# A change to a kernel

A Trainium2 kernel in raw Bass. Each change is traced through the code before it is run; then its result is given, and at the end why.

## The inputs

From the reference program:

~~~python
kernel_name = 'mk_conv_preact_d2_conv_nchw384_r4_25cd39'
_drawn_inputs = setup_inputs
def setup_inputs(seed: int=0):
    np.random.seed(seed)
    _w = jnp.asarray
    def _rec_inputs():
        import jax
        import jax.numpy as jnp
        _gk = jax.random.key(seed)
        x = -0.0002221 + 1 * jax.random.normal(jax.random.fold_in(_gk, 1), (16, 96, 16, 16), jnp.float32)
        return x
    x = _rec_inputs()
    def _L0_conv_setup():
        import jax, jax.numpy as jnp
        import numpy as np
        from jax import lax
        NUM_HEADS = 8
        EPS = 1e-12
        def _l2norm(t):
            n = jnp.sqrt(jnp.sum(t * t, axis=-1, keepdims=True))
            return t / jnp.maximum(n, EPS)
        key = jax.random.key(seed)
        k1, k2, k3, k4 = jax.random.split(key, 4)
        b, c, h, w = (16, 96, 16, 16)
        x = jax.random.normal(k1, (b, c, h, w), dtype=jnp.float32)
        w_qkv = jax.random.normal(k2, (3 * c, c), dtype=jnp.float32) * (1.0 / np.sqrt(c))
        w_dw = jax.random.normal(k3, (3 * c, 1, 3, 3), dtype=jnp.float32) * (1.0 / 3.0)
        w_proj = jax.random.normal(k4, (c, c), dtype=jnp.float32) * (1.0 / np.sqrt(c))
        temperature = jnp.ones((1, NUM_HEADS, 1, 1), dtype=jnp.float32)
        return {'x': x, 'w_qkv': w_qkv, 'w_dw': w_dw, 'w_proj': w_proj, 'temperature': temperature}
    _L0_conv_all = _L0_conv_setup()
    _L0_conv_in = {k: v for k, v in _L0_conv_all.items() if k in ('w_qkv', 'w_dw', 'w_proj', 'temperature')}
    del _L0_conv_all
    def _L1_conv_setup():
        import jax, jax.numpy as jnp
        import numpy as np
        B, C, H, W = (32, 96, 28, 28)
        E, HID, K = (4, 96, 2)
        key = jax.random.key(seed)
        ks = jax.random.split(key, 5)
        x = jax.random.normal(ks[0], (B, C, H, W), jnp.float32)
        gate_w = jax.random.normal(ks[1], (C, E), jnp.float32) * 0.02
        gate_b = jnp.zeros((E,), jnp.float32)
        w1 = jax.random.normal(ks[2], (E, HID, C), jnp.float32) * 0.02
        b1 = jnp.zeros((E, HID), jnp.float32)
        w2 = jax.random.normal(ks[3], (E, C, HID), jnp.float32) * 0.02
        b2 = jnp.zeros((E, C), jnp.float32)
        return {'x': x, 'gate_w': gate_w, 'gate_b': gate_b, 'w1': w1, 'b1': b1, 'w2': w2, 'b2': b2}
    _L1_conv_all = _L1_conv_setup()
    _L1_conv_in = {k: v for k, v in _L1_conv_all.items() if k in ('gate_w', 'gate_b', 'w1', 'b1', 'w2', 'b2')}
    del _L1_conv_all
    return {'x': x, 'L0_conv_w_qkv': _L0_conv_in['w_qkv'], 'L0_conv_w_dw': _L0_conv_in['w_dw'], 'L0_conv_w_proj': _L0_conv_in['w_proj'], 'L0_conv_temperature': _L0_conv_in['temperature'], 'L1_conv_gate_w': _L1_conv_in['gate_w'], 'L1_conv_gate_b': _L1_conv_in['gate_b'], 'L1_conv_w1': _L1_conv_in['w1'], 'L1_conv_b1': _L1_conv_in['b1'], 'L1_conv_w2': _L1_conv_in['w2'], 'L1_conv_b2': _L1_conv_in['b2']}
def setup_inputs(seed=0):
    import zlib
    import numpy as np
    out = dict(_drawn_inputs(seed))
    spreads = {'L0_conv_temperature': (1.0, 0.6),
     'L1_conv_gate_b': (0.0, 0.8),
     'L1_conv_b1': (0.0, 0.335),
     'L1_conv_b2': (0.0, 0.1)}
    factors = {'L1_conv_gate_w': 8.0}
    for name, (base, spread) in spreads.items():
        noise = np.random.default_rng([zlib.crc32(name.encode()), seed]).standard_normal(out[name].shape)
        drawn = base * np.exp(spread * noise) if base else spread * noise
        out[name] = jnp.asarray(drawn.astype(out[name].dtype))
    for name, factor in factors.items():
        out[name] = (out[name] * factor).astype(out[name].dtype)
    return out
~~~

## The kernel

This version passes the check below. Parts that the changes do not touch are left out, as marked.

~~~python
from contextlib import ExitStack
import concourse.bass as bass
from concourse import mybir
ALU = mybir.AluOpType
ACT = mybir.ActivationFunctionType
AX = mybir.AxisListType
F32 = mybir.dt.float32
F16 = mybir.dt.float16
BF16 = mybir.dt.bfloat16
B, C, H, W = 16, 96, 16, 16
HW = H * W
PAIRS = B // 2
T = 2 * HW
TILES = T // 128
TAPS = 9
# ... lines 16 to 18 left out
EXPERTS = 4
ED = EXPERTS * C
MT = ED // 128
QK = 2 * C
GN_EPS = 1e-5
L2_EPS = 1e-12
# ... lines 25 to 32 stand in the diff
NT = PAIRS * TILES
CHUNKS = [(0, 4), (4, PAIRS)]
HT = PAIRS * MT
CHAIN_COLS = [(0, 2), (2, 6), (6, 10), (10, 16), (16, 20), (20, 24), (24, 26), (26, 30), (30, 32)]
TURN_CHAIN = {0: 1, 1: 2, 3: 3, 4: 4, 6: 5, 7: 6}
# ... lines 38 to 46 stand in the diff
    CONST_AT[_n] = (_at, _at + _w)
    _at += _w
CONST_W = _at
def build(nc, x, w_qkv, w_dw, w_proj, temperature, gate_w, gate_b, w1, b1, w2, b2, consts, out):
    ctx = ExitStack()
    with ctx:
        def sb(name, shape, dt=F32):
            return ctx.enter_context(nc.sbuf_tensor(name, shape, dt))
        def sem(name):
            return ctx.enter_context(nc.semaphore(name))
        cst = sb("cst", [128, CONST_W])
        def const(name, parts):
            a, b = CONST_AT[name]
            return cst[0:parts, a:b]
# ... lines 61 to 72 left out
        b2_sb = sb("b2_sb", [EXPERTS, C])
        ones = sb("ones", [128, 128])
# ... lines 75 to 99 left out
        w2T = sb("w2T", [128, MT, C])
        x_sb = sb("x_sb", [C, PAIRS, T])
# ... lines 102 to 135 left out
        hidden = sb("hidden", [128, PAIRS, MT, T])
# ... lines 137 to 145 left out
        tied = sb("tied", [128, NT, 16])
        beaten = sb("beaten", [128, NT, 16])
        rank = sb("rank", [128, NT, EXPERTS])
        chosen = sb("chosen", [128, 2, NT, EXPERTS])
        present = sb("present", [128, 3, 2, EXPERTS])
        top_all = sb("top_all", [128, 2, NT, EXPERTS])
        top = sb("top", [128, 2, NT])
# ... lines 153 to 181 stand in the diff
            return ctx.enter_context(nc.psum_tensor(name, [128, width], F32))
        qk_ps = [ps("qk_ps0"), ps("qk_ps1")]
        v_ps = ps("v_ps", 1024)
        sc_ps = ps("sc_ps")
        small_ps = ps("small_ps")
        out_ps = ps("out_ps")
# ... lines 188 to 194 stand in the diff
        MEAN, DEVI, VAR = 0, 32, 64
        SQ, RK = QK, QK + 4
        COUNT, BIAS = 0, 64
        def logit_ps(p, n=1):
            if p < 3:
                return small_ps[:, 96 + 16 * p:96 + 16 * (p + n)]
# ... lines 201 to 229 left out
        norm_done = sem("norm_done")
# ... lines 231 to 251 left out
        rk_taken = sem("rk_taken")
# ... lines 253 to 260 left out
        x1_done = sem("x1_done")
# ... lines 262 to 272 left out
        g_exp_ready = sem("g_exp_ready")
        top_diff_ready = sem("top_diff_ready")
# ... lines 275 to 290 stand in the diff
        stored = [sem(f"stored{p}") for p in range(2)]
        x_dram = x.rearrange("(i b) c h w -> i c b (h w)", b=2)
        out_dram = out.rearrange("(i b) c h w -> i c b (h w)", b=2)
        def wait(eng, s, value):
            if value > 0:
                eng.wait_ge(s, value)
        def chunk(c):
            return slice(CHUNKS[c][0] * TILES, CHUNKS[c][1] * TILES)
# ... lines 299 to 305 left out
        def v_window(dy, dx):
            at = (1 + dy) * VP + 2 + dx
# ... lines 308 to 310 left out
        def wait_hidden_taken(eng, h):
            if h in RELU_DVE:
                eng.wait_ge(hid_by_dve, by_dve(h))
            else:
                eng.wait_ge(hid_by_act, h + 1 - by_dve(h))
        def gate_beaten(eng, c):
            t = chunk(c)
            eng.wait_ge(compared, 3 * c + 1)
            eng.tensor_tensor(tied[:, t, :], ties[:, t, :],
                              const("tri", 128).unsqueeze(1).broadcast_to([128, t.stop - t.start, 16]), ALU.mult)\
               .then_inc(compared, 1)
            eng.wait_ge(compared, 3 * c + 2)
            eng.tensor_tensor(beaten[:, t, :], tied[:, t, :],
                              beats[:, t, :, :].rearrange("p t e j -> p t (e j)"), ALU.add).then_inc(compared, 1)
# ... lines 325 to 376 left out
        def _(eng):
            eng.dma_start(cst[:, :], consts).then_inc(in_c, 16)
            def copy_late():
# ... lines 380 to 382 left out
                for m in range(MT):
                    a = eng.activation(w2T[:, m, :], out_ps[:, C * (m + 1):C * (m + 2)], ACT.Copy,
                                       scale=w1_back[:, m:m + 1])
# ... lines 386 to 402 left out
            def square_dev(k):
                lo, hi = CHAIN_COLS[k]
                eng.wait_ge(mean_ready, k + 1)
                eng.activation(dev2[:, lo:hi], norm_ps[k][0:C, DEVI + lo:DEVI + hi], ACT.Square).then_inc(dev_ready, 1)
            def normalise(i):
# ... lines 408 to 410 left out
                for b in range(2):
                    a = eng.activation(xs[p][:, b * HW:(b + 1) * HW], x_sb[:, i, b * HW:(b + 1) * HW], ACT.Identity,
                                       scale=rstd[:, 2 * i + b:2 * i + b + 1], bias=shift[:, 2 * i + b:2 * i + b + 1])
# ... lines 414 to 425 left out
            def shift_low(i):
# ... lines 427 to 430 left out
                eng.copy(inner(x_lo[p], 2)[:, :, :, 0:W - 1], src[:, :, :, 1:W]).then_inc(lo_ready, 1)
            def heads_exp(a):
                eng.wait_ge(max_ready, a + 1)
                for b in range(2):
                    e = eng.activation(sc_exp[:, b, :], sc_qk[:, b, :], ACT.Exp, bias=neg_max[:, b:b + 1],
                                       accum_out=sc_sum[:, b:b + 1])
                e.then_inc(exp_ready, 1)
            def take_mix(a):
                eng.wait_ge(mix_done, a + 1)
                wait(eng, out_done, a)
                eng.copy(mix_sb[:, :, :], mix_ps[0:C, 0:QK].rearrange("p (b o) -> p b o", b=2)).then_inc(mix_ready, 1)
            def normalise2(i):
                at = 16 + 2 * i
                eng.wait_ge(norm_done, Y_CHAIN[i] + 1)
                wait(eng, gate_done, i - 3)
                wait(eng, xn2_lo_ready, i - 3)
                for b in range(2):
                    a = eng.activation(xn2[i % 4][:, b * HW:(b + 1) * HW], x_sb[:, i, b * HW:(b + 1) * HW],
                                       ACT.Identity, scale=rstd[:, at + b:at + b + 1], bias=shift[:, at + b:at + b + 1])
                a.then_inc(xn2_ready, 1)
            def high_xn2(i):
                eng.wait_ge(xn2_ready, i + 1)
                eng.copy(xn2_hi[:, i, :], xn2[i % 4][:, :]).then_inc(xn2_hi_ready, 1)
            def relu(h):
                m, n = h // MT, h % MT
                eng.wait_ge(hid_done, h + 1)
                eng.activation(hidden[:, m, n, :], hid_ps[h % 4], ACT.Relu, bias=b1_scaled[:, n:n + 1])\
                   .then_inc(hid_by_act, 1)
            def gate_exps(c):
                eng.wait_ge(g_in_ready, c + 1)
                eng.activation(g_exp[:, chunk(c), :], g_in[:, chunk(c), :], ACT.Exp).then_inc(g_exp_ready, 1)
            def top_exps(c):
                eng.wait_ge(top_diff_ready, c + 1)
                eng.activation(top_exp[:, chunk(c)], top_diff[:, chunk(c)], ACT.Exp).then_inc(top_exp_ready, 1)
            def take_u(n):
# ... lines 466 to 471 stand in the diff
            eng.copy(wv_hi[:, :], out_ps[0:C, 0:C]).then_inc(wv_set, 1)
            shift_high(0)
            high_weights(1)
            high_weights(2)
            for i in range(PAIRS):
# ... lines 477 to 491 left out
                if i >= 5:
                    normalise2(i - 5)
                    high_xn2(i - 5)
                if i == 0:
                    copy_late()
# ... lines 497 to 542 stand in the diff
            for p in range(2):
                for t in (x_a[p], x_lo[p]):
                    for row in (0, H + 1):
                        eng.memset(t[0:C, :, :, row, :], 0.0)
# ... lines 547 to 549 left out
            eng.memset(ones[:, :], 1.0).then_inc(ones_set, 1)
            def low_parts(i):
                p = i % 2
                eng.wait_ge(hi_mid, i + 1)
                wait(eng, tile_done, 4 * (i - 1))
                eng.tensor_tensor(inner(x_lo[p], 1), xs[p][:, :].rearrange("c (b h w) -> c b h w", b=2, w=W),
                                  inner(x_a[p], 1), ALU.subtract).then_inc(lo_mid, 1)
# ... lines 557 to 560 left out
            def sum_squares(a):
                sq = qk_sq[:, :, :].rearrange("p (b h) o -> p b h o", b=2)
                eng.wait_ge(qk_taken, 2 * a + 2)
                eng.tensor_tensor(sq_sum[:, :, :], sq[:, :, 0, :], sq[:, :, 1, :], ALU.add).then_inc(sq_ready, 1)
# ... lines 565 to 587 left out
            sum_squares(7)
            head_rnorm(7)
# ... lines 590 to 616 stand in the diff
                eng.wait_ge(prep, 5)
                for s in range(3):
                    to = sc_ps[0:C, s * C:(s + 1) * C] if s < 2 else out_ps[0:C, 0:C]
                    mm = eng.transpose(to, wqkv_scaled[:, s, :], const("ident", C)[:, 0:C])
                mm.then_inc(wT_ready, 1)
            def prepare_late():
                eng.wait_ge(w1_step, 5)
                eng.transpose(out_ps[0:C, 0:C], wproj_sb[:, :], const("ident", C)[:, 0:C])
                for m in range(MT):
                    eng.transpose(mix_ps[0:C, m * 128:(m + 1) * 128], w1_scaled[:, m, :], const("ident", 128))
                    mm = eng.transpose(out_ps[:, C * (m + 1):C * (m + 2)], w2_sb[:, m * 128:(m + 1) * 128],
                                       const("ident", C)[:, 0:C])
                mm.then_inc(late_T, 1)
            def conv_taps(i, n, first, last):
                p, b, half = i % 2, n // 2, n % 2
                if half == 0 and first == 0:
                    wait(eng, qk_taken, 2 * i + b - 1)
                to = qk_ps[b][:, half * QK:(half + 1) * QK]
                if i == 0 or i == 1 and n == 0:
# ... lines 636 to 638 left out
                    for t in range(first, last):
# ... lines 640 to 646 left out
                        mm = eng.matmul(to, lo, w_a[0:C, t, :], start=False, stop=(t == TAPS - 1),
                                        skip_group_check=True)
                else:
# ... lines 650 to 653 left out
                    for t in range(first, last):
                        dy, dx = t // 3, t % 3
                        eng.matmul(to, window(x_a[p][:, dx, b], half, dy), w_a[:, t, :], start=(t == 0), stop=False,
                                   skip_group_check=True)
                        mm = eng.matmul(to, window(x_b[p][:, dx, b], half, dy), w_b[:, t, :], start=False,
                                        stop=False, skip_group_check=True)
                        if dx == 2:
                            mm = eng.matmul(to, window(x_c[p][:, b], half, dy), w_c[:, dy, :], start=False,
# ... lines 662 to 664 left out
            def keep_warm(n, to=qk_ps[1]):
                for _ in range(n):
                    eng.matmul(to[:, 0:128], ones[:, :], ones[:, :], start=True, stop=True)
            def norm_means(k, gates):
# ... lines 669 to 680 left out
            def norm_vars(k):
                lo, hi = CHAIN_COLS[k]
                eng.wait_ge(vd_ready, k + 1)
                eng.matmul(norm_ps[k][0:C, VAR + lo:VAR + hi], const("avg", C), var_dev[:, lo:hi], start=True, stop=True)\
                   .then_inc(var_ready, 1)
            def project_v(i):
# ... lines 687 to 693 left out
                for b in range(2):
                    to = v_bank[b][0:C, VP:VP + VLEN].rearrange("c (h w) -> c h w", w=VP)[:, :, 2:VP]
                    for n, (wt, xt) in enumerate(((wv_hi, x_a), (wv_lo, x_a), (wv_hi, x_lo))):
                        mm = eng.matmul(to, wt[:, :], inner(xt[p], 1)[:, b], start=(n == 0), stop=(n == 2))
# ... lines 698 to 705 left out
            def norms(a):
# ... lines 707 to 709 left out
                for b in range(2):
                    for kind in range(2):
                        at = SQ + 2 * kind + b
                        mm = eng.matmul(sc_ps[0:C, at:at + 1], sq_sum[:, b, kind * C:(kind + 1) * C],
# ... lines 714 to 719 left out
            def mix_heads(a):
                eng.wait_ge(attn_ready, a + 1)
                if a == 0:
                    eng.wait_ge(late_set, 2)
                    eng.wait_ge(w1_lo_set, 1)
                if a == PAIRS - 1:
                    eng.wait_ge(logit_free, 4)
                for b in range(2):
                    mm = eng.matmul(mix_ps[0:C, b * C:(b + 1) * C], attn[:, b, :], wprojT[:, :], start=True, stop=True)
                mm.then_inc(mix_done, 1)
            def apply_mix(a):
                eng.wait_ge(mix_ready, a + 1)
                eng.wait_ge(tap_done, 8 * (a + 1))
                wait(eng, x1_done, a)
                for b in range(2):
                    mm = eng.matmul(out_ps[0:C, b * HW:(b + 1) * HW], mix_sb[:, b, :],
                                    v_acc[a % 3][:, b, :].rearrange("c (h w) -> c h w", w=VP)[:, :, 0:W],
                                    start=True, stop=True)
                mm.then_inc(out_done, 1)
            def gate(p, chains, mixes):
                eng.wait_ge(xn2_ready, p + 1)
                wait(eng, logit_free, min(p, 5))
                if p < 3:
                    eng.wait_ge(norm_done, chains)
                else:
                    eng.wait_ge(mix_ready, mixes)
                for t in range(TILES):
                    mm = eng.matmul(logit_ps(p)[:, 4 * t:4 * t + 4], xn2[p % 4][:, t * 128:(t + 1) * 128],
                                    gate_w_sb[:, :], start=True, stop=True)
                mm.then_inc(gate_done, 1)
            def first(h):
# ... lines 751 to 759 left out
                to = hid_ps[h % 4]
                eng.matmul(to, w1_hi[:, n, :], xn2_hi[:, m, :], start=True, stop=False)
                eng.matmul(to, w1_lo[:, n, :], xn2_hi[:, m, :], start=False, stop=False)
                eng.matmul(to, w1_hi[:, n, :], xn2_lo[:, m, :], start=False, stop=True).then_inc(hid_done, 1)
# ... lines 764 to 770 left out
            for i in range(PAIRS):
# ... lines 772 to 796 left out
                if i >= 5:
                    gate(i - 5, {5: 5, 6: 6, 7: 7}[i], 0)
# ... lines 799 to 869 stand in the diff
                    eng.wait_ge(logit_free, PAIRS)
                elif i == 1:
                    wait_hidden_taken(eng, HT - 1)
                else:
# ... lines 874 to 887 stand in the diff
                    t = slice(b * HW, (b + 1) * HW)
# ... lines 889 to 912 stand in the diff
            def prep_scales():
                eng.wait_ge(in_w, 32)
                eng.tensor_reduce(max_w[:, :], wqkv_sb[:, :, :], AX.X, ALU.max, apply_absolute_value=True)
                eng.tensor_reduce(max_dw[:, :], wdw_sb[:, :, :], AX.X, ALU.max, apply_absolute_value=True)\
                   .then_inc(prep, 1)
            def combine_scales():
# ... lines 919 to 925 left out
                eng.reciprocal(row_scale[:, :], row_max[:, :]).then_inc(prep, 1)
            def scale_weights():
                eng.wait_ge(prep, 4)
                eng.tensor_tensor(wqkv_scaled[:, :, :], wqkv_sb[:, :, :],
                                  row_scale[:, :].unsqueeze(2).broadcast_to([C, 3, C]), ALU.mult).then_inc(prep, 1)
                eng.tensor_scalar(v_taps[:, :], wdw_sb[:, 2, :], row_max[:, 2:3], 1.0 / X_SCALE,
                                  ALU.mult, ALU.mult).then_inc(prep, 1)
# ... lines 933 to 937 left out
            def low_weights(g):
                eng.wait_ge(wc_hi_set, g + 1)
                eng.tensor_tensor(w_b[0:C, 3 * g:3 * g + 3, :], wc[:, 3 * g:3 * g + 3, :],
                                  w_a[0:C, 3 * g:3 * g + 3, :], ALU.subtract).then_inc(wc_lo_set, 1)
            def prep_weights():
# ... lines 943 to 948 left out
                eng.tensor_tensor(wv_lo[:, :], out_ps[0:C, 0:C], wv_hi[:, :], ALU.subtract).then_inc(wv_set, 1)
# ... lines 950 to 956 left out
            def prep_w1():
# ... lines 958 to 962 left out
                eng.scalar_tensor_tensor(out=w1_top[:, :], in0=abs_b1[:, :], scalar=1.0 / 1024, in1=max_w1[:, :],
                                         op0=ALU.mult, op1=ALU.max).then_inc(w1_step, 1)
# ... lines 965 to 976 left out
            def low_w1():
                eng.wait_ge(late_set, 1)
                eng.tensor_tensor(w1_lo[:, :, :], mix_ps[0:C, 0:ED].rearrange("p (m d) -> p m d", m=MT),
                                  w1_hi[:, :, :], ALU.subtract).then_inc(w1_lo_set, 1)
            def prep_late():
# ... lines 982 to 985 left out
                eng.tensor_tensor(floors[:, :, :], floors[:, :, :], floors[:, :, :], ALU.mult).then_inc(floors_set, 1)
                eng.tensor_tensor(temp_own[:, :], temp_all[:, :],
                                  const("head", C).rearrange("p (h e) -> p h e", e=D)[:, :, 0], ALU.mult)\
                   .then_inc(temp_ready, 1)
                eng.wait_ge(temp_ready, 1)
                eng.tensor_reduce(temp_sb[:, :], temp_own[:, :], AX.X, ALU.add).then_inc(temp_ready, 1)
# ... lines 992 to 997 stand in the diff
                s.then_inc(stats_done, 1)
            def x_stats(i):
                eng.wait_ge(in_x[i], 16)
                image_stats(i, 2 * i)
            def x1_stats(i):
                eng.wait_ge(x1_done, i + 1)
# ... lines 1004 to 1009 left out
            def add_dev(k):
                lo, hi = CHAIN_COLS[k]
                eng.wait_ge(mv_ready, k + 1)
                eng.wait_ge(dev_ready, k + 1)
                eng.tensor_tensor(var_dev[:, lo:hi], mv[:, lo:hi, 1], dev2[:, lo:hi], ALU.add).then_inc(vd_ready, 1)
            def add_eps(k):
                lo, hi = CHAIN_COLS[k]
                eng.wait_ge(var_ready, k + 1)
                eng.tensor_scalar(var_eps[:, lo:hi], norm_ps[k][0:C, VAR + lo:VAR + hi], GN_EPS, X_SCALE ** -2,
                                  ALU.add, ALU.mult).then_inc(eps_ready, 1)
            def make_shift(k):
                lo, hi = CHAIN_COLS[k]
                eng.wait_ge(rstd_ready, k + 1)
                eng.scalar_tensor_tensor(out=shift[:, lo:hi], in0=norm_ps[k][0:C, MEAN + lo:MEAN + hi], scalar=-1.0,
                                         in1=rstd[:, lo:hi], op0=ALU.mult, op1=ALU.mult).then_inc(norm_done, 1)
            OUTER = [(dy, dx) for dy in (-1, 0, 1) for dx in (-1, 0, 1) if (dy, dx) != (0, 0)]
            def taps(i, lo, hi):
                if lo == 0:
                    eng.wait_ge(v_init, i + 1)
                for n in range(lo, hi):
                    dy, dx = OUTER[n]
                    t = 3 * (dy + 1) + dx + 1
                    wait(eng, tap_done, 8 * i + n)
# ... lines 1033 to 1067 left out
            def head_attn(a):
                eng.wait_ge(exp_ready, a + 1)
                eng.reciprocal(sc_rec[:, :], sc_sum[:, :]).then_inc(rec_set, 1)
                eng.wait_ge(rec_set, a + 1)
                wait(eng, mix_done, a)
                for b in range(2):
                    s = eng.scalar_tensor_tensor(out=attn[:, b, :].rearrange("p (h e) -> p h e", h=HEADS),
                                                 in0=sc_exp[:, b, :].unsqueeze(1).broadcast_to([C, HEADS, D]),
                                                 scalar=sc_rec[:, b:b + 1],
                                                 in1=const("head", C).rearrange("p (h e) -> p h e", h=HEADS),
                                                 op0=ALU.mult, op1=ALU.mult)
                s.then_inc(attn_ready, 1)
# ... lines 1080 to 1086 left out
            def relu(h):
                m, n = h // MT, h % MT
                eng.wait_ge(hid_done, h + 1)
                eng.tensor_scalar(hidden[:, m, n, :], hid_ps[h % 4], b1_scaled[:, n:n + 1], 0.0, ALU.add, ALU.max)\
                   .then_inc(hid_by_dve, 1)
            steps = [0]
            def step(ins):
                steps[0] += 1
                ins.then_inc(g_step, 1)
                eng.wait_ge(g_step, steps[0])
            def gate_logits(c):
# ... lines 1098 to 1101 left out
                eng.tensor_tensor(g_in[:, t, :], flat, g_max[:, t].unsqueeze(2).broadcast_to(list(flat.shape)),
                                  ALU.subtract).then_inc(g_in_ready, 1)
# ... lines 1104 to 1126 left out
            def gate_scores(c):
# ... lines 1128 to 1131 left out
                step(eng.tensor_tensor(g_prob[:, t, :], g_exp[:, t, :],
                                       g_rec[:, t].unsqueeze(2).broadcast_to([128, n, EXPERTS]), ALU.mult))
                step(eng.tensor_tensor(top_all[:, :, t, :], chosen[:, :, t, :],
                                       g_prob[:, t, :].unsqueeze(1).broadcast_to([128, 2, n, EXPERTS]), ALU.mult))
                step(eng.tensor_reduce(top[:, :, t], top_all[:, :, t, :], AX.X, ALU.add))
                eng.tensor_tensor(top_diff[:, t], top[:, 1, t], top[:, 0, t], ALU.subtract).then_inc(top_diff_ready, 1)
            def gate_weights(c):
# ... lines 1139 to 1160 stand in the diff
            prep_scales()
            add_dev(0)
            add_eps(0)
            combine_scales()
            make_shift(0)
# ... lines 1166 to 1183 left out
            for i in range(1, PAIRS):
# ... lines 1185 to 1193 left out
                if i in TURN_CHAIN:
                    add_eps(TURN_CHAIN[i])
                taps(i, 5, 6)
                head_factors(i - 1)
                taps(i, 6, 8)
                if i in TURN_CHAIN:
                    make_shift(TURN_CHAIN[i])
# ... lines 1201 to 1208 stand in the diff
                    head_attn(i - 1)
                if i == 1:
                    x_stats(5)
                if i == 2:
                    x_stats(6)
                    x_stats(7)
                if i + 1 in TURN_CHAIN:
# ... lines 1216 to 1221 stand in the diff
            head_max(7)
            add_mix(6)
            take_logits(3)
            head_attn(7)
# ... lines 1226 to 1244 stand in the diff
            gate_weights(0)
            take_logits(5, 3)
            gate_logits(1)
            gate_split(0)
            gate_compare(1)
# ... lines 1250 to 1299 stand in the diff
    t = {n: np.zeros((128, w), np.float32) for n, w in CONSTS}
    t["ident"][:] = np.eye(128)
    same = (c[:, None] // GROUP == c[None, :] // GROUP) / GROUP
    t["avg"][:C] = same
    t["dev"][:C] = np.eye(C) - same
    t["head"][:C] = c[:, None] // D == c[None, :] // D
# ... lines 1306 to 1315 stand in the diff
def kernel(**inputs):
    import numpy as np
# ... lines 1318 to 1321 left out
    named = [(n, np.ascontiguousarray(inputs[n])) for n in _INS] + [("consts", constants())]
# ... lines 1323 to 1329 left out
~~~

## The check

Each version is built for the chip and then run in the instruction-level simulator with its race detector on. The run must end, and the outputs must be finite and agree with the reference within bounds. A version can fail by a data race, a semaphore race, a deadlock, NaN or inf, wrong values, a read of memory that it has not written, or a refusal by the build. The simulator fills memory that was never written with NaN and refuses most reads of bytes that still belong to an earlier tile.

## Change 1, to the kernel above

~~~diff
--- before.py
+++ after.py
@@ -25,8 +25,7 @@
 X_SCALE = 16.0
 W_SCALE = 16.0
 TINY = 1e-20
-URANK = 6
-U = 2 * URANK
+U = 3
 VP = W + 2
 VLEN = H * VP
 PACKS = 6
@@ -38,9 +37,9 @@
 X_CHAIN = [0, 1, 1, 2, 2, 3, 3, 3]
 Y_CHAIN = [4, 4, 5, 5, 6, 7, 7, 8]
 STATS_BEFORE = [1, 3, 5, 9, 10, 12, 13, 15, 16]
-RELU_DVE = (2, 6, 16, 18)
+RELU_DVE = (2, 6, 18, 20, 22)
 CONSTS = [("ident", 128), ("avg", C), ("dev", C), ("head", C), ("slot", D), ("tri", 16),
-          ("sel", 2), ("part", 3)]
+          ("own", 12)]
 CONST_AT = {}
 _at = 0
 for _n, _w in CONSTS:
@@ -153,29 +152,17 @@
         top_diff = sb("top_diff", [128, NT])
         top_exp = sb("top_exp", [128, NT])
         top_den = sb("top_den", [128, NT])
-        top_w = sb("top_w", [128, 2, NT])
-        tw_hi = sb("tw_hi", [128, 2, NT], BF16)
-        tw_rest = sb("tw_rest", [128, 2, NT])
-        tw_mid = sb("tw_mid", [128, 2, NT], BF16)
-        tw_lo = sb("tw_lo", [128, 2, NT], BF16)
+        top_w = sb("top_w", [128, NT])
+        tw_rest = sb("tw_rest", [128, NT])
         u_tok = sb("u_tok", [128, NT, U], BF16)
         ident_bf = sb("ident_bf", [128, 128], BF16)
         u_sb = sb("u_sb", [U, B * HW], BF16)
-        on_rows = sb("on_rows", [U, 2 * EXPERTS])
-        on_cols = sb("on_cols", [EXPERTS, U])
-        spread0 = sb("spread0", [U, EXPERTS])
-        spread1 = sb("spread1", [U, EXPERTS])
-        spread = sb("spread", [U, ED], BF16)
-        bias_hi = sb("bias_hi", [U, C], BF16)
-        bias_rest = sb("bias_rest", [U, C])
-        bias_mid = sb("bias_mid", [U, C], BF16)
-        bias_lo = sb("bias_lo", [U, C], BF16)
-        bias32 = sb("bias32", [U, C])
-        bias_a = sb("bias_a", [U, C])
-        bias_b = sb("bias_b", [U, C])
-        bias_c = sb("bias_c", [U, C])
-        bias_d = sb("bias_d", [U, C])
-        bias_u = sb("bias_u", [U, C], BF16)
+        ones_bf = sb("ones_bf", [U, 128], BF16)
+        slope_e = sb("slope_e", [128, 2, EXPERTS])
+        slope_cols = sb("slope_cols", [EXPERTS, 2])
+        slope_own = sb("slope_own", [128, 2, MT, EXPERTS])
+        slope = sb("slope", [128, 2, MT])
+        bias_col = sb("bias_col", [C, 2])
         h_mixed = [sb(f"h_mixed{p}", [128, MT, T]) for p in range(2)]
         out_sb = xs
         def ps(name, width=512):
@@ -188,7 +175,7 @@
         mix_ps = ps("mix_ps")
         v_bank = [v_ps[:, 0:512], v_ps[:, 512:1024]]
         hid_ps = [qk_ps[0][:, :], qk_ps[1][:, :], v_bank[0], v_bank[1]]
-        coef_ps = hid_ps[0:3]
+        w0_ps = hid_ps[0:2]
         y_ps = [mix_ps[:, :], v_bank[1]]
         uT_bank = [sc_ps, out_ps, sc_ps, out_ps]
         norm_ps = [small_ps[:, 0:96]] * 8 + [sc_ps[:, 256:352]]
@@ -275,16 +262,17 @@
         top_exp_ready = sem("top_exp_ready")
         present_ready = sem("present_ready")
         count_done = sem("count_done")
-        on_cols_ready = sem("on_cols_ready")
-        spread_ready = sem("spread_ready")
+        cols_step = sem("cols_step")
+        slope_ready = sem("slope_ready")
         bias_done = sem("bias_done")
-        bias_copied = sem("bias_copied")
-        bias_step = sem("bias_step")
         bias_ready = sem("bias_ready")
         u_ready = sem("u_ready")
         uT_done = sem("uT_done")
         u_taken = sem("u_taken")
-        coef_done = sem("coef_done")
+        w0_done = sem("w0_done")
+        coef_set = sem("coef_set")
+        x1_biased = sem("x1_biased")
+        second_done = sem("second_done")
         mixed_done = sem("mixed_done")
         y_done = sem("y_done")
         y_taken = sem("y_taken")
@@ -466,6 +454,14 @@
                 eng.wait_ge(uT_done, n + 1)
                 eng.copy(u_sb[:, n * 1024:(n + 1) * 1024],
                          uT_bank[n][0:U, :].bitcast(BF16)[:, 0:1024]).then_inc(u_taken, 1)
+            def coefs(i):
+                eng.wait_ge(w0_done, i + 1)
+                if i == 0:
+                    eng.wait_ge(slope_ready, 1)
+                for m in range(MT):
+                    wait(eng, second_done, MT * (i - 2) + m + 1 if i >= 2 else 0)
+                    eng.activation(h_mixed[i % 2][:, m, :], w0_ps[i % 2], ACT.Identity, scale=slope[:, 0, m:m + 1],
+                                   bias=slope[:, 1, m:m + 1]).then_inc(coef_set, 1)
             square_dev(0)
             normalise(0)
             high_weights(0)
@@ -497,46 +493,54 @@
                 if i == PAIRS - 1:
                     normalise2(3)
                     high_xn2(3)
-                if i >= 1:
+                if 1 <= i < PAIRS - 1:
                     heads_exp(i - 1)
             take_qk(7, 1)
+            heads_exp(6)
+            normalise2(4)
+            relu(0)
             take_mix(6)
-            relu(0)
-            normalise2(4)
             relu(1)
+            high_xn2(4)
             heads_exp(7)
-            high_xn2(4)
+            take_mix(7)
             relu(3)
+            square_dev(7)
             relu(4)
-            take_mix(7)
             gate_exps(0)
-            square_dev(7)
             relu(5)
             square_dev(8)
             normalise2(5)
             normalise2(6)
             relu(7)
             normalise2(7)
+            high_xn2(5)
             relu(8)
+            high_xn2(6)
+            relu(9)
+            high_xn2(7)
+            relu(10)
             top_exps(0)
-            high_xn2(5)
-            relu(9)
-            relu(10)
-            high_xn2(6)
+            relu(11)
+            relu(12)
             gate_exps(1)
-            relu(11)
-            high_xn2(7)
-            for h in (12, 13, 14, 15, 17):
+            for h in (13, 14, 15, 16, 17, 19):
                 relu(h)
             take_u(0)
-            for h in (19, 20, 21, 22, 23):
-                relu(h)
+            relu(21)
+            coefs(0)
+            relu(23)
             eng.wait_ge(bias_done, 1)
-            eng.copy(bias32[:, :], small_ps[0:U, BIAS:BIAS + C]).then_inc(bias_copied, 1)
+            eng.copy(bias_col[:, :], small_ps[0:C, BIAS:BIAS + 2]).then_inc(bias_ready, 1)
+            take_u(1)
+            coefs(1)
             top_exps(1)
-            take_u(1)
+            coefs(2)
             take_u(2)
+            coefs(3)
             take_u(3)
+            for i in range(4, PAIRS):
+                coefs(i)
         @block.gpsimd
         def _(eng):
             eng.memset(minus_half[:, :], -0.5).then_inc(ones_set, 1)
@@ -590,27 +594,9 @@
             low_xn2(4)
             root(7)
             root(8)
-            gate_beaten(eng, 0)
             low_xn2(5)
             low_xn2(6)
             low_xn2(7)
-            steps = [0]
-            def step(ins):
-                steps[0] += 1
-                ins.then_inc(bias_step, 1)
-                eng.wait_ge(bias_step, steps[0])
-            def part(k):
-                return const("part", U)[:, k:k + 1].broadcast_to([U, C])
-            eng.wait_ge(bias_copied, 1)
-            step(eng.tensor_copy(bias_hi[:, :], bias32[:, :]))
-            step(eng.tensor_tensor(bias_rest[:, :], bias32[:, :], bias_hi[:, :], ALU.subtract))
-            step(eng.tensor_copy(bias_mid[:, :], bias_rest[:, :]))
-            step(eng.tensor_tensor(bias_lo[:, :], bias_rest[:, :], bias_mid[:, :], ALU.subtract))
-            eng.tensor_tensor(bias_a[:, :], bias_hi[:, :], part(0), ALU.mult)
-            eng.tensor_tensor(bias_b[:, :], bias_mid[:, :], part(1), ALU.mult)
-            step(eng.tensor_tensor(bias_c[:, :], bias_lo[:, :], part(2), ALU.mult))
-            step(eng.tensor_tensor(bias_d[:, :], bias_a[:, :], bias_b[:, :], ALU.add))
-            eng.tensor_tensor(bias_u[:, :], bias_d[:, :], bias_c[:, :], ALU.add).then_inc(bias_ready, 1)
         @block.tensor
         def _(eng):
             def prepare_qkv():
@@ -799,71 +785,76 @@
                 if i + 1 < PAIRS:
                     project_v(i + 1)
             gram(7)
-            mix_heads(6)
             first(0)
             norms(7)
+            mix_heads(6)
             first(1)
             apply_mix(6)
             spread_rk(7)
             gate(3, 0, 7)
             first(2)
             first(3)
+            mix_heads(7)
             first(4)
-            eng.wait_ge(rk_taken, PAIRS)
-            keep_warm(2, sc_ps[:, 256:512])
-            mix_heads(7)
+            norm_means(7, 3)
+            apply_mix(7)
+            norm_vars(7)
             first(5)
-            apply_mix(7)
-            norm_means(7, 3)
             gate(4, 0, 8)
-            norm_vars(7)
+            norm_means(8, 3)
             first(6)
-            norm_means(8, 3)
+            norm_vars(8)
             first(7)
-            norm_vars(8)
             first(8)
+            gate(5, 0, 8)
             first(9)
-            gate(5, 0, 8)
             first(10)
             gate(6, 0, 8)
             first(11)
+            first(12)
             gate(7, 0, 8)
-            for h in range(12, 18):
+            for h in range(13, 19):
                 first(h)
             def turn_u(n):
+                eng.wait_ge(u_ready, n // 2 + 1)
+                if n == 0:
+                    eng.wait_ge(norm_done, 9)
+                elif n == 1:
+                    eng.wait_ge(x1_done, PAIRS)
+                else:
+                    eng.wait_ge(u_taken, n - 1)
                 for s in range(8):
                     mm = eng.transpose(uT_bank[n][0:U, :].bitcast(BF16)[:, s * 128:(s + 1) * 128],
                                        u_tok[:, 8 * n + s, :], ident_bf[:, :])
                 mm.then_inc(uT_done, 1)
-            first(18)
+            turn_u(0)
             first(19)
             eng.wait_ge(present_ready, 1)
-            eng.wait_ge(norm_done, 9)
             both = present[:, 2, :, :]
-            eng.matmul(small_ps[0:U, COUNT:COUNT + 2 * EXPERTS], ones[:, 0:U], both.rearrange("p r e -> p (r e)"),
+            eng.matmul(small_ps[:, COUNT:COUNT + 2 * EXPERTS], ones[:, :], both.rearrange("p r e -> p (r e)"),
                        start=True, stop=True)
             for r in range(2):
-                mm = eng.matmul(small_ps[0:EXPERTS, 16 + r * URANK:16 + (r + 1) * URANK], both[:, r, :],
-                                ones[:, 0:URANK], start=True, stop=True)
+                mm = eng.matmul(small_ps[0:EXPERTS, 16 + r:17 + r], both[:, r, :], ones[:, 0:1],
+                                start=True, stop=True)
             mm.then_inc(count_done, 1)
             first(20)
             first(21)
-            eng.wait_ge(u_ready, 1)
-            eng.wait_ge(x1_done, PAIRS)
-            turn_u(0)
             turn_u(1)
-            for h in range(22, HT):
-                first(h)
-            eng.wait_ge(on_cols_ready, 1)
-            eng.matmul(small_ps[0:U, BIAS:BIAS + C], on_cols[:, :], b2_sb[:, :], start=True, stop=True)\
+            first(22)
+            def weight(i):
+                if i < 2:
+                    wait_hidden_taken(eng, HT - 4 + i)
+                else:
+                    eng.wait_ge(coef_set, MT * (i - 1))
+                    eng.wait_ge(x1_biased, i - 1)
+                eng.wait_ge(u_taken, i // 2 + 1)
+                eng.matmul(w0_ps[i % 2], ones_bf[:, :], u_sb[:, i * T:(i + 1) * T], start=True, stop=True)\
+                   .then_inc(w0_done, 1)
+            weight(0)
+            first(23)
+            eng.wait_ge(cols_step, 2)
+            eng.matmul(small_ps[0:C, BIAS:BIAS + 2], b2_sb[:, :], slope_cols[:, :], start=True, stop=True)\
                .then_inc(bias_done, 1)
-            def coef(i, m):
-                if i == 0:
-                    wait_hidden_taken(eng, HT - 4 + m)
-                else:
-                    eng.wait_ge(mixed_done, MT * (i - 1) + m + 1)
-                eng.matmul(coef_ps[m], spread[:, m * 128:(m + 1) * 128], u_sb[:, i * T:(i + 1) * T],
-                           start=True, stop=True).then_inc(coef_done, 1)
             def second(i):
                 if i == 0:
                     eng.wait_ge(mix_ready, PAIRS)
@@ -874,14 +865,9 @@
                     eng.wait_ge(y_taken, i - 1)
                 to = y_ps[i % 2][0:C, :]
                 for m in range(MT):
-                    coef(i + 1, m)
                     eng.wait_ge(mixed_done, MT * i + m + 1)
-                    eng.matmul(to, w2T[:, m, :], h_mixed[i % 2][:, m, :], start=(m == 0), stop=False,
-                               skip_group_check=True)
-                if i == 0:
-                    eng.wait_ge(bias_ready, 1)
-                eng.matmul(to, bias_u[:, :], u_sb[:, i * T:(i + 1) * T], start=False, stop=True,
-                           skip_group_check=True).then_inc(y_done, 1)
+                    mm = eng.matmul(to, w2T[:, m, :], h_mixed[i % 2][:, m, :], start=(m == 0), stop=(m == MT - 1))\
+                        .then_inc(second_done, 1)
             def last_second(i):
                 eng.wait_ge(mixed_done, MT * i + MT)
                 for b in range(2):
@@ -889,24 +875,20 @@
                     to = y_ps[1 if b == 0 else 0][0:C, t]
                     eng.wait_ge(y_taken, i - 1 + b)
                     for m in range(MT):
-                        eng.matmul(to, w2T[:, m, :], h_mixed[i % 2][:, m, t], start=(m == 0), stop=False)
-                    eng.matmul(to, bias_u[:, :], u_sb[:, i * T + b * HW:i * T + (b + 1) * HW], start=False, stop=True)\
-                       .then_inc(y_done, 1)
-            eng.wait_ge(spread_ready, 1)
-            eng.wait_ge(u_taken, 1)
-            for m in range(MT):
-                coef(0, m)
+                        mm = eng.matmul(to, w2T[:, m, :], h_mixed[i % 2][:, m, t], start=(m == 0), stop=(m == MT - 1))
+                    mm.then_inc(y_done, 1)
             keep_warm(3, mix_ps[:, 256:512])
             second(0)
-            eng.wait_ge(u_taken, 2)
+            weight(1)
+            turn_u(2)
+            weight(2)
             second(1)
-            eng.wait_ge(u_ready, 2)
-            turn_u(2)
             turn_u(3)
-            second(2)
-            for i in range(3, PAIRS - 1):
-                eng.wait_ge(u_taken, 3 if i < 5 else 4)
+            weight(3)
+            for i in range(2, PAIRS - 1):
                 second(i)
+                if i + 2 < PAIRS:
+                    weight(i + 2)
             last_second(PAIRS - 1)
         @block.vector
         def _(eng):
@@ -992,6 +974,7 @@
                 eng.wait_ge(temp_ready, 2)
                 eng.wait_ge(floors_set, 2)
                 eng.tensor_copy(ident_bf[:, :], const("ident", 128))
+                eng.memset(ones_bf[:, :], 1.0)
             def image_stats(i, at):
                 for b in range(2):
                     s = eng.bn_stats(stats[:, at + b, :], x_sb[:, i, b * HW:(b + 1) * HW])
@@ -1139,22 +1122,13 @@
                 t = chunk(c)
                 eng.wait_ge(top_exp_ready, c + 1)
                 step(eng.tensor_scalar(top_den[:, t], top_exp[:, t], 1.0, None, ALU.add))
-                step(eng.reciprocal(top_w[:, 0, t], top_den[:, t]))
-                step(eng.tensor_tensor(top_w[:, 1, t], top_exp[:, t], top_w[:, 0, t], ALU.mult))
+                step(eng.reciprocal(top_w[:, t], top_den[:, t]))
             def gate_split(c):
                 t = chunk(c)
-                step(eng.tensor_copy(tw_hi[:, :, t], top_w[:, :, t]))
-                step(eng.tensor_tensor(tw_rest[:, :, t], top_w[:, :, t], tw_hi[:, :, t], ALU.subtract))
-                step(eng.tensor_copy(tw_mid[:, :, t], tw_rest[:, :, t]))
-                step(eng.tensor_tensor(tw_lo[:, :, t], tw_rest[:, :, t], tw_mid[:, :, t], ALU.subtract))
-            def gate_parts(c):
-                t = chunk(c)
-                n = t.stop - t.start
-                for part, at, k in ((tw_hi, 0, 3), (tw_mid, 3, 2), (tw_lo, 5, 1)):
-                    s = eng.tensor_copy(
-                        u_tok[:, t, :].rearrange("p t (r u) -> p r t u", r=2)[:, :, :, at:at + k],
-                        part[:, :, t].unsqueeze(3).broadcast_to([128, 2, n, k]))
-                s.then_inc(u_ready, 1)
+                step(eng.tensor_copy(u_tok[:, t, 0], top_w[:, t]))
+                step(eng.tensor_tensor(tw_rest[:, t], top_w[:, t], u_tok[:, t, 0], ALU.subtract))
+                step(eng.tensor_copy(u_tok[:, t, 1], tw_rest[:, t]))
+                eng.tensor_tensor(u_tok[:, t, 2], tw_rest[:, t], u_tok[:, t, 1], ALU.subtract).then_inc(u_ready, 1)
             eng.memset(v_ps[0:C, :], 0.0).then_inc(v_zero, 1)
             x_stats(0)
             channel_means(0)
@@ -1201,8 +1175,6 @@
                 head_max(i - 1)
                 if i >= 2:
                     add_mix(i - 2)
-                if i == PAIRS - 1:
-                    head_attn(i - 1)
                 if i >= 2:
                     x1_stats(i - 2)
                 if i < PAIRS - 1:
@@ -1216,6 +1188,7 @@
                     channel_means(TURN_CHAIN[i + 1])
                 if i >= 5:
                     take_logits(i - 5)
+            head_attn(6)
             head_norms(7)
             head_scores(7)
             head_factors(7)
@@ -1226,19 +1199,20 @@
             x1_stats(6)
             channel_means(7)
             gate_logits(0)
+            add_dev(7)
             relu(2)
             add_mix(7)
-            add_dev(7)
+            add_eps(7)
             x1_stats(7)
             channel_means(8)
-            add_eps(7)
             take_logits(4)
+            make_shift(7)
             gate_compare(0)
             add_dev(8)
-            make_shift(7)
             add_eps(8)
             relu(6)
             make_shift(8)
+            gate_beaten(eng, 0)
             gate_rank(0)
             gate_present(0)
             gate_scores(0)
@@ -1250,50 +1224,57 @@
             gate_beaten(eng, 1)
             gate_rank(1)
             gate_present(1)
-            gate_parts(0)
-            relu(16)
+            relu(18)
             eng.wait_ge(count_done, 1)
-            eng.tensor_scalar(on_rows[:, :], small_ps[0:U, COUNT:COUNT + 2 * EXPERTS], 1.0, None, ALU.min)
-            eng.tensor_scalar(on_cols[:, :], small_ps[0:EXPERTS, 16:16 + U], 1.0, None, ALU.min)\
-               .then_inc(on_cols_ready, 1)
-            eng.wait_ge(on_cols_ready, 1)
-            step(eng.tensor_scalar(spread0[:, :], on_rows[:, 0:EXPERTS], const("sel", U)[:, 0:1], None, ALU.mult))
-            step(eng.scalar_tensor_tensor(out=spread1[:, :], in0=on_rows[:, EXPERTS:2 * EXPERTS],
-                                          scalar=const("sel", U)[:, 1:2], in1=spread0[:, :],
-                                          op0=ALU.mult, op1=ALU.add))
-            eng.tensor_copy(spread[:, :].rearrange("p (e d) -> p e d", e=EXPERTS),
-                            spread1[:, :].unsqueeze(2).broadcast_to([U, EXPERTS, C])).then_inc(spread_ready, 1)
-            relu(18)
+            eng.tensor_scalar(slope_e[:, 1, :], small_ps[:, COUNT + EXPERTS:COUNT + 2 * EXPERTS], 1.0, None, ALU.min)
+            step(eng.tensor_scalar(slope_cols[:, 1:2], small_ps[0:EXPERTS, 17:18], 1.0, None, ALU.min))
+            eng.scalar_tensor_tensor(out=slope_e[:, 0, :], in0=small_ps[:, COUNT:COUNT + EXPERTS], scalar=1.0,
+                                     in1=slope_e[:, 1, :], op0=ALU.min, op1=ALU.subtract).then_inc(cols_step, 1)
+            eng.scalar_tensor_tensor(out=slope_cols[:, 0:1], in0=small_ps[0:EXPERTS, 16:17], scalar=1.0,
+                                     in1=slope_cols[:, 1:2], op0=ALU.min, op1=ALU.subtract).then_inc(cols_step, 1)
+            eng.wait_ge(cols_step, 1)
+            step(eng.tensor_tensor(slope_own[:, :, :, :], slope_e[:, :, :].unsqueeze(2).broadcast_to([128, 2, MT, EXPERTS]),
+                                   const("own", 128).rearrange("p (m e) -> p m e", m=MT).unsqueeze(1)
+                                   .broadcast_to([128, 2, MT, EXPERTS]), ALU.mult))
+            eng.tensor_reduce(slope[:, :, :], slope_own[:, :, :, :], AX.X, ALU.add).then_inc(slope_ready, 1)
+            relu(20)
+            relu(22)
             def mix(i):
-                wait(eng, y_done, i - 1)
                 for m in range(MT):
                     wait_hidden_taken(eng, MT * i + m)
-                    eng.wait_ge(coef_done, MT * i + m + 1)
-                    eng.tensor_tensor(h_mixed[i % 2][:, m, :], hidden[:, i, m, :], coef_ps[m], ALU.mult)\
+                    eng.wait_ge(coef_set, MT * i + m + 1)
+                    eng.tensor_tensor(h_mixed[i % 2][:, m, :], h_mixed[i % 2][:, m, :], hidden[:, i, m, :], ALU.mult)\
                        .then_inc(mixed_done, 1)
+            def add_bias(i):
+                eng.wait_ge(w0_done, i + 1)
+                if i == 0:
+                    eng.wait_ge(bias_ready, 1)
+                eng.scalar_tensor_tensor(out=x_sb[:, i, :], in0=w0_ps[i % 2][0:C, :], scalar=bias_col[:, 0:1],
+                                         in1=x_sb[:, i, :], op0=ALU.mult, op1=ALU.add).then_inc(x1_biased, 1)
             def add(i):
-                eng.wait_ge(y_done, i + 1)
+                eng.wait_ge(second_done, MT * (i + 1))
+                eng.wait_ge(x1_biased, i + 1)
                 wait(eng, stored[i % 2], 16 * (i // 2))
-                eng.tensor_tensor(out_sb[i % 2][:, :], x_sb[:, i, :], y_ps[i % 2][0:C, :], ALU.add)\
-                   .then_inc(y_taken, 1)
+                eng.scalar_tensor_tensor(out=out_sb[i % 2][:, :], in0=y_ps[i % 2][0:C, :], scalar=bias_col[:, 1:2],
+                                         in1=x_sb[:, i, :], op0=ALU.add, op1=ALU.add).then_inc(y_taken, 1)
             mix(0)
             gate_scores(1)
-            mix(1)
             gate_weights(1)
             gate_split(1)
-            gate_parts(1)
+            add_bias(0)
+            mix(1)
+            add_bias(1)
             add(0)
-            mix(2)
-            add(1)
-            for i in range(3, PAIRS):
+            for i in range(2, PAIRS):
                 mix(i)
+                add_bias(i)
                 add(i - 1)
             for b in range(2):
                 t = slice(b * HW, (b + 1) * HW)
-                eng.wait_ge(y_done, PAIRS + b)
+                eng.wait_ge(y_done, b + 1)
                 eng.wait_ge(stored[1], 16 * (PAIRS // 2 - 1))
-                eng.tensor_tensor(out_sb[1][:, t], x_sb[:, PAIRS - 1, t], y_ps[1 - b][0:C, t], ALU.add)\
-                   .then_inc(y_taken, 1)
+                eng.scalar_tensor_tensor(out=out_sb[1][:, t], in0=y_ps[1 - b][0:C, t], scalar=bias_col[:, 1:2],
+                                         in1=x_sb[:, PAIRS - 1, t], op0=ALU.add, op1=ALU.add).then_inc(y_taken, 1)
 def constants():
     import numpy as np
     c = np.arange(C)
@@ -1306,10 +1287,8 @@
     t["slot"][:C] = c[:, None] % D == np.arange(D)[None, :]
     e = np.arange(EXPERTS)
     t["tri"][:] = (e[None, :] < e[:, None]).reshape(1, 16)
-    bias_part = [0, 1, 2, 0, 1, 0]
-    for k in range(U):
-        t["sel"][k, k // URANK] = bias_part[k % URANK] == 0
-        t["part"][k, bias_part[k % URANK]] = 1.0
+    row = np.arange(128)[:, None] + 128 * np.arange(MT)[None, :]
+    t["own"][:] = (row[:, :, None] // C == e[None, None, :]).reshape(128, MT * EXPERTS)
     return np.concatenate([t[n] for n, _ in CONSTS], axis=1)
 _INS = ["x", "L0_conv_w_qkv", "L0_conv_w_dw", "L0_conv_w_proj", "L0_conv_temperature", "L1_conv_gate_w",
         "L1_conv_gate_b", "L1_conv_w1", "L1_conv_b1", "L1_conv_w2", "L1_conv_b2"]
~~~

### Trace

1. The hunks, in order.
- `U` goes from 12 to 3; `RELU_DVE = (2, 6, 18, 20, 22)`; constant `own` (width 12) replaces `sel` and `part`.
- SBUF: `top_w`, `tw_rest` lose a dim; new `ones_bf`, `slope_e`, `slope_cols`, `slope_own`, `slope`, `bias_col`.
- PSUM: `w0_ps = hid_ps[0:2]`, the banks of `qk_ps0`, `qk_ps1`.
- Semaphores: new `cols_step`, `slope_ready`, `w0_done`, `coef_set`, `x1_biased`, `second_done`.
- ScalarE: new `coefs` writes `h_mixed`; tail reordered; `heads_exp(6)` moved; copy into `bias_col`.
- GpSimd: `gate_beaten(eng, 0)` and the bias block go, with their `bias_copied`, `bias_step` waits.
- TensorE: tail reordered; waits move into `turn_u`; count matmuls resized; new `weight`; `second` increments `second_done`; `y_done` only in `last_second`.
- VectorE: `memset(ones_bf)`; new `gate_split`; `head_attn(6)` moved; `gate_beaten(eng, 0)` added; slope block; `mix` in place; `add_bias`; `add`.
- `constants` fills `own`.

2. Values. The two weights sum to 1, so the old coefficient `w0*on0 + w1*on1` equals `w0*(on0-on1) + on1`: scale `slope[:,0]`, bias `slope[:,1]`. The matmul of `ones_bf` [3,128] with `u_sb` [3,512] sums three bf16 parts into [128,512] fp32, one bank. `b2_sb` [4,96] with `slope_cols` [4,2] gives [96,2] at columns 64 to 65. `own` picks expert `row // 96`. Each `scalar_tensor_tensor` has one PSUM tensor input, and the pointer scalars are [P,1] in SBUF. The algebra and shapes agree.

3. `weight`, `coefs`, `mix`, `second`. `weight(0)` waits hidden 20 taken (bank 20 % 4 = 0), `weight(1)` hidden 21 (bank 1). `weight(2)` waits `coef_set` 3 and `x1_biased` 1, the two readers of `w0_ps[0]`; `weight(7)` waits 18 and 6. `u_taken` i//2+1 matches 1024 columns for two pairs. `coefs(2)`, m=0, waits `second_done` 1, the reader of `h_mixed[0][:,0]`; `coefs(7)`, m=2, waits 18. `mix(i)` waits `coef_set` 3i+m+1. Does `add_bias(i)` collide with `coefs(i)` on the `w0_ps` bank? `mix(i)` precedes it on VectorE and has waited `coef_set` 3i+3, so the ScalarE reads are complete. `y_ps[1]` is `v_bank[1]`, freed by `wait_hidden_taken(eng, HT - 1)` in `second(1)`.

4. Cycles in the tail. TensorE: `weight(0)`, `first(23)`, bias matmul, `second(0)`, `weight(1)`, `turn_u(2)`, `weight(2)`. ScalarE: `take_u(0)`, `relu(21)`, `coefs(0)`, `relu(23)`, bias copy, `take_u(1)`, `coefs(1)`, `top_exps(1)`, `coefs(2)`. `coefs(0)` needs `slope_ready` (after `count_done`, issued after `first(19)`) and `weight(0)`, which needs VectorE `relu(20)`; both arrive. `turn_u(2)` needs `u_ready` 2, from `gate_split(1)`, from `top_exps(1)`, after `coefs(1)`, whose `weight(1)` is ahead of `turn_u(2)`. `weight(2)` needs `add_bias(0)`, which follows `gate_split(1)`. `second(2)` needs `y_taken` 1 from `add(0)`, which needs `second_done` 3. `add(6)` needs 21, the total of `second(0..6)`. `y_done` reaches 1 and 2, as the last loop waits. No cycle appears among printed waits. The waits in `first`, `norm_means` and `spread_rk` are left out.

5. `small_ps` bank. The count matmuls lost `eng.wait_ge(norm_done, 9)`; it now stands in `turn_u(0)`, earlier on TensorE. They now write all 128 partitions, columns 0 to 7 and 16 to 17. The logits of pairs 0 to 2 in this bank were freed by `wait(eng, logit_free, min(p, 5))` in `gate(5)`. The bias matmul waits `cols_step` 2, incremented by the last VectorE reader of the bank; two increments from one FIFO queue, so values 1 and 2 each have one source.

6. `ones_bf`. The `memset` carries no increment, but many later VectorE instructions increment semaphores TensorE waits on before `weight(0)`, for example `u_ready`. It is written before its first read.

7. Slope block, read by read. The Trainium skill's page "VectorE: DVE Perf Modes" warns that a same-engine read after a write needs a semaphore. `slope_e[:,1]` is written without an increment, then `step(...)` waits on the next instruction, which covers both on the FIFO queue. `eng.wait_ge(cols_step, 1)` covers `slope_e[:,0]` before `slope_own`; `step` covers `slope_own` before the reduce. Each read has its wait.

8. In-place writes. `add_bias(i)` rewrites `x_sb[:, i]`; ScalarE's `normalise2(i)` read it before `coefs(0)`, which `mix` waits on. `add(i)` waits `x1_biased` i+1 before reading the result: `add(0)` waits 1, `add(6)` waits 7.

9. The last pair. VectorE ends with `mix(7)`, `add_bias(7)`, `add(6)`, then the final loop, which reads `x_sb[:, 7, t]`. Is that read ordered after the write in `add_bias(7)`? `add_bias(7)` makes `x1_biased` 8. `add(6)` waits only 7. The loop waits `y_done` b+1 and `stored[1]` 48. `y_done` comes from `last_second(7)`, which waits `mixed_done` 24 (from `mix(7)`, before `add_bias(7)`) and `y_taken` i-1+b. For b=0 that is 6, met by `add(5)`, before `add_bias(7)`. For b=1 it is 7, met by `add(6)`, which covers the second half only. `stored[1]` 48 is the store of pair 5, which the passing sequence released after `add(5)`; the store lines are left out. `weight(7)`, the last TensorE wait on `x1_biased`, asks for 6. So for b=0 no semaphore chain leads from `add_bias(7)` to the read of `x_sb[:, 7, 0:256]`. The old kernel wrote `x_sb` last in `add_mix`, covered by `x1_done`; this write is new. The same skill page notes that one intervening VectorE op removed staleness in a measurement, but that is timing: `add(6)` adds no wait on value 8. The pair stays without a semaphore edge on every schedule.

10. `gate_beaten(eng, 0)` on VectorE waits `compared` 1 and 2 itself, after `gate_compare(0)` on the same queue; `gate_beaten(eng, 1)` uses 4 and 5. One engine now increments it. The waits of `gate_rank` are left out.

11. Reordered middle. `heads_exp(6)` still runs once, before `take_mix(6)`; `head_attn(6)` waits `exp_ready` 7 and precedes `mix_heads(6)` through `attn_ready` 7. `mix_heads(7)` waits `logit_free` 4, from `take_logits(3)`, ahead of `head_attn(7)`. `norm_means(7, 3)` now precedes `apply_mix(7)`; it depends on `channel_means(7)` after `x1_stats(6)`, which needs only pair 6. The removed `rk_taken` wait guarded the removed `keep_warm` into `sc_ps`; `turn_u(0)` writes `sc_ps` after `norm_done` 9, far later on VectorE than `head_factors(7)` and than `head_max(7)`, which reads `sc_ps` and increments `rk_taken`.

12. Weighing. Values, operands and the printed waits close in steps 2 to 8, 10 and 11. Step 9 leaves a VectorE write and a later VectorE read of `x_sb[:, 7, 0:256]` with no wait on `x1_biased` 8, while every other pair has that wait. If the detector credited the intervening `add(6)`, the run would pass, and that possibility is real. The forecast is a data race in the final loop, at b=0.

Verdict before the run: it fails with a data race (chance of passing: 40 in 100).

### Result

The version failed with a data race.

~~~text
RaceCondition: Single-core race (core 0)
READ(x_sb) without proper synchronization with prior op WRITE(x_sb) which is DVE instruction #385, but this READ is only synchronized with DVE instructions through #384.
Prior Instruction I-2804 : DVE TensorScalarPtr wait:S[w0_done]>=8 out=[dt.float32@x_sb_set+3584:[[4096, 96], [1, 512]]] in=[dt.float32@qk_ps1_set:[[512, 96], [1, 512]], dt.float32@bias_col_set:[[2, 96], [1, 1]], dt.float32@x_sb_set+3584:[[4096, 96], [1, 512]]] op0=AluOpType.mult reverse0=False op1=AluOpType.add reverse1=False apply_transpose=False is_tensor_scalar_addr=False is_scalar_tensor_tensor=True is_tensor_tensor_scan=False negate_second_output=False  update:S[x1_biased]++1
Current Instruction I-2811 : DVE TensorScalarPtr wait:S[stored1]>=48 out=[dt.float32@xs1_set:[[512, 96], [1, 256]]] in=[dt.float32@v_ps_set+512:[[1024, 96], [1, 256]], dt.float32@bias_col_set+1:[[2, 96], [1, 1]], dt.float32@x_sb_set+3584:[[4096, 96], [1, 256]]] op0=AluOpType.add reverse0=False op1=AluOpType.add reverse1=False apply_transpose=False is_tensor_scalar_addr=False is_scalar_tensor_tensor=True is_tensor_tensor_scan=False negate_second_output=False  update:S[y_taken]++1
Prior Instruction Traceback:
  File
~~~

## Trying a fix

Step 9 of the trace found this fault. The prior instruction in the message is `add_bias(7)`, waiting `w0_done` 8 and writing `x_sb` at 3584, column 0 of pair 7; the current one is the final loop at b=0, waiting `stored1` 48. DVE #385 lacks a wait on `x1_biased` 8.

~~~diff
--- before.py
+++ after.py
@@ -1273,4 +1273,5 @@
                 t = slice(b * HW, (b + 1) * HW)
                 eng.wait_ge(y_done, b + 1)
+                eng.wait_ge(x1_biased, PAIRS)
                 eng.wait_ge(stored[1], 16 * (PAIRS // 2 - 1))
                 eng.scalar_tensor_tensor(out=out_sb[1][:, t], in0=y_ps[1 - b][0:C, t], scalar=bias_col[:, 1:2],
~~~

Each of the eight `add_bias` calls increments `x1_biased` once, so value 8 is reached only when the write of pair 7 is complete, and that write is already issued ahead of the wait on the same queue. No deadlock can come from it. Both halves are covered. The remaining risk is a second fault hidden behind the first, such as in the output stores or the values of the last pair, whose lines are partly left out. Chance of passing: 85 in 100.

The patched version passed the check.

The run confirms that the race is gone and that no second fault shows; the patched version was not run on a chip. The patch cures the fault and keeps the whole change. Only the order of the final reads after `add_bias(7)` is added; at b=1 the wait is already met. One reading in the cause is false: "DVE #385 lacks a wait". #385 is the write, and the read I-2811 lacks the wait.

## Why change 1 failed

The deciding rule, which the message bears out: on VectorE the detector wants a read after a write covered by a wait or an explicit drain, and queue order alone does not order this read after the write. The passing kernel had no `add_bias` write to order.

Harm on a chip is unsettled (not run). The Trainium skill's "VectorE: DVE Perf Modes" says a same-engine read after a write needs a semaphore, yet it measured that one intervening VectorE op removes the stale read. `add(6)` is such an op.

The trace in hindsight. Step 9 decided it: it named the write, the read and the missing wait as the message reports them. One detail of step 5 is wrong and has no bearing on the fault: only the count matmul into columns 0 to 7 writes all 128 partitions, while those into columns 16 and 17 write `small_ps[0:EXPERTS]`, 4 partitions.

The result settles the doubt of step 12: the detector does not credit the intervening `add(6)`. The patched version passes in the simulator, so the waits closed in steps 3 to 8, 10 and 11 raise no further report there. Steps 4, 9 (the release of `stored[1]` 48), 10 and 11 rested in part on left-out lines; step 11 did not say so for `norm_means` and `head_factors`. The trace named no second fault, and none showed.

To carry over. When a change adds an in-place write inside a loop and guards its reader with a new semaphore, check that the reads of a separately written last trip are ordered after the last write too, by a wait for that semaphore's final value, by a chain of waits that covers the write, as `y_done` does at b=1, or, where write and read are on the same engine, by an explicit drain between them. On VectorE the race detector does not count queue order, or an instruction in between, as ordering a read after a write.
